# A change to a kernel

A Trainium2 kernel in raw Bass. Each change is traced through the code before it is run; then its result is given, and at the end why.

## The inputs

From the reference program:

~~~python
kernel_name = 'mk_metaformer_d2_conv_nchw512_r4_996d38'
~~~

The reference program's inputs, by name, type and shape:

~~~text
x: float32 [2, 128, 16, 16]
L0_conv_norm_w: float32 [128]
L0_conv_norm_b: float32 [128]
L0_conv_in_proj_w: float32 [512, 128]
L0_conv_conv_w: float32 [256, 1, 4]
L0_conv_conv_b: float32 [256]
L0_conv_x_proj_w: float32 [40, 256]
L0_conv_dt_proj_w: float32 [256, 8]
L0_conv_dt_proj_b: float32 [256]
L0_conv_A_log: float32 [256, 16]
L0_conv_D: float32 [256]
L0_conv_out_proj_w: float32 [128, 256]
L0_ffn_gate_w: float32 [128, 8]
L0_ffn_w1: float32 [8, 128, 512]
L0_ffn_b1: float32 [8, 512]
L0_ffn_w2: float32 [8, 512, 128]
L0_ffn_b2: float32 [8, 128]
L0_ffn_ln_g: float32 [128]
L0_ffn_ln_b: float32 [128]
L1_conv_A: float32 [16]
L1_ffn_W_gate: float32 [128, 16]
L1_ffn_W1: float32 [16, 128, 256]
L1_ffn_W2: float32 [16, 256, 128]
~~~

## The kernel

This version passes the check below. Parts that the changes do not touch are left out, as marked.

~~~python
from contextlib import ExitStack
import numpy as np
import concourse.bass as bass
from concourse import mybir
F32 = mybir.dt.float32
F32R = mybir.dt.float32r
BF16 = mybir.dt.bfloat16
ALU = mybir.AluOpType
ACT = mybir.ActivationFunctionType
AX = mybir.AxisListType
NB = 2
C = 128
H = 16
T = 256
TT = T // 128
DI = 256
DC = DI // 128
NS = 16
TAPS = 4
DTR = 8
BC = 2 * NS
PAD = 4
AHEAD = 4
EXPERTS = (8, 16)
UNITS = 16
UW = 256
UC = UW // 128
TOPK = 2
CLAMP = 10.0
RING = 2
STAGED = 4
PAIR = 2
NP = NS // PAIR
WARM_PAIR = 4
PASSES = 2 * NB
ACC = TT * UNITS
SPAN = (UNITS // EXPERTS[0], UNITS // EXPERTS[1])
C_PARTS = ((0, 1), (1, 4), (4, NP))
COLS = {}
# ... lines 40 to 42 left out
                      ("ln_b", 1), ("gate0", EXPERTS[0]), ("gate1", EXPERTS[1]), ("b1", UNITS * UC), ("dt_b", DC)):
    COLS[_name] = (_at, _at + _width)
    _at += _width
PACKED = _at
SEMS = """
x0_loaded x1_loaded params_loaded taps_loaded rows_loaded decay_loaded b2_loaded w1_0_loaded w2_0_loaded w1_1_loaded w2_1_loaded
ident_ready ones_ready pad_ready a_exp a_ready diag_ready decay_ready
pool_chain dve_chain act_chain
xt_ps var1 rstd1 var2 rstd2 xtok_ready taps_ps taps_ready wv_ps wv_ready xs_tok xs_ps xs_ready conv_ps xc_ready z_ps sz_ready
bct_ps bct_ready c_row_ready c_row_stored c0_loaded c1_loaded c2_loaded dt_ps abs_done r_done relu_done exp_dt ln_dt dt0_ready rounded dt1_ready dtx_ready
conv1_ps
b_ready dbx_done da_done h_done hc_done y_done
yz_ready o_ps var3 rstd3 var4 rstd4 rstd5 xn_tok xn_ps x_full x_hi_ready xsplit logit_ps z_sub z_tanh comb_ready
comb_ps combT_ready b2_ps
w1_hi_done w1_staged h_ready gelu_done w2_done acc_started acc_done
var6 rstd6 var7 rstd7
out_ps out_sb out_stored
""".split()
def bass_metaformer(nc, x, packed, taps, rows, w1_0, w2_0, b2, decay, w1_1, w2_1, c_rows, out):
    with ExitStack() as ctx:
        def sb(name, shape, dt=F32):
            return ctx.enter_context(nc.sbuf_tensor(name, shape, dt))
        def per_batch(name, shape, dt=F32):
            return [sb(f"{name}_{b}", shape, dt) for b in range(NB)]
        x_cm = sb("x_cm", [C, NB, T])
# ... lines 68 to 73 left out
        def col(name):
            return par[:, COLS[name][0]:COLS[name][1]]
# ... lines 76 to 95 left out
        dtx = per_batch("dtx", [128, DC, T])
        da = [sb(f"da_{p}", [128, PAIR, DC, T]) for p in range(AHEAD)]
        hs = [sb(f"hs_{p}", [128, PAIR, DC, T]) for p in range(RING)]
        cb = sb("cb", [128, NP, PAIR, T])
        taps_sb = cb[:, NP - DC:NP].rearrange("p c i t -> p c (i t)")
        hc = [sb(f"hc_{p}", [128, PAIR, DC, T]) for p in range(RING)]
        yz = dtx
        stats = per_batch("stats", [128, TT, 6])
        mv = per_batch("mv", [128, TT, 2])
        veps = per_batch("veps", [128, TT])
        rstd = per_batch("rstd", [128, TT])
        rstd_b = per_batch("rstd_b", [128, TT])
        norm_a = per_batch("norm_a", [128, TT, C])
        norm_b = per_batch("norm_b", [128, TT, C])
        t_tok = per_batch("t_tok", [128, TT, C])
        xg_tok = per_batch("xg_tok", [128, TT, C])
        x_full = per_batch("x_full", [C, T])
        x_hi = per_batch("x_hi", [C, T], F32R)
        x_lo = per_batch("x_lo", [C, T], F32R)
        mx = per_batch("mx", [128, TT])
        z_sub = [[sb(f"z_sub_{l}_{b}", [128, TT, EXPERTS[l]]) for b in range(NB)] for l in range(2)]
        z_den = [[sb(f"z_den_{l}_{b}", [128, TT, EXPERTS[l]]) for b in range(NB)] for l in range(2)]
        z_exp = [[sb(f"z_exp_{l}_{b}", [128, TT, EXPERTS[l]]) for b in range(NB)] for l in range(2)]
        prob = [[sb(f"prob_{l}_{b}", [128, TT, EXPERTS[l] + 8]) for b in range(NB)] for l in range(2)]
        left = [[sb(f"left_{l}_{b}", [128, TT, EXPERTS[l] + 8]) for b in range(NB)] for l in range(2)]
        top2 = per_batch("top2", [128, TT, 8])
        zsum = per_batch("zsum", [128, TT])
        comb8 = per_batch("comb8", [128, TT, EXPERTS[0]])
        comb = [[sb(f"comb_{l}_{b}", [128, TT, UNITS]) for b in range(NB)] for l in range(2)]
        combT = per_batch("combT", [EXPERTS[0], T])
        w1_hi = [sb(f"w1_hi_{p}", [C, UW], F32R) for p in range(STAGED)]
        w1_lo = [sb(f"w1_lo_{p}", [C, UW], F32R) for p in range(STAGED)]
        hid = [sb(f"hid_{p}", [128, UC, T]) for p in range(RING)]
        acc = [sb(f"acc_{k}", [128, TT, C]) for k in range(2 * NB)]
        out_sb = per_batch("out_sb", [C, T])
        def banks(name, n):
            return ctx.enter_context(nc.psum_tensor(name, [128, n, 512], F32))
        dbx_ps, bc_rows = banks("dbx_ps", 2 * RING), banks("bc_ps", 2)
        y_ps, m_ps = banks("y_ps", 1)[:, 0, :], banks("m_ps", 1)[:, 0, :]
        dbx = [dbx_ps[:, 2 * p:2 * p + 2, :].rearrange("p i (c t) -> p i c t", c=DC) for p in range(RING)]
        h_ps, o_ps = bc_rows, dbx_ps
        m_tok = m_ps[:, 0:T].rearrange("p (t c) -> p t c", t=TT)
        m_norm = m_ps[:, T:2 * T].rearrange("p (t c) -> p t c", t=TT)
        m_top = m_ps[:, T:T + 8 * TT].rearrange("p (t e) -> p t e", t=TT)
        y_bank = [m_ps, y_ps]
        y_sum = [a.rearrange("p (c t) -> p c t", c=DC) for a in y_bank]
        b_ps, f_ps = bc_rows[:, 0, :], bc_rows[:, 1, :]
        xt_ps = [dbx_ps[:, 0, :], dbx_ps[:, 1, :]]
        x_at = [a[:, 0:T].rearrange("p (t c) -> p t c", t=TT) for a in xt_ps]
        xs_a = [a[:, T:2 * T].rearrange("p (t c) -> p t c", t=TT) for a in xt_ps]
        xs_ps = [dbx_ps[:, 2, :], dbx_ps[:, 3, :]]
        taps_ps = conv_ps = [b_ps, f_ps]
        wv_ps = z_ps = y_ps
        dt0_ps, dt1_ps = (m_ps, y_ps), f_ps
        conv1_ps = f_ps
        bct_ps = [dbx_ps[:, 2, :], y_ps]
        warm_ps = dbx_ps[:, 3, :]
        def halves(bank):
            return bank.rearrange("p (c t) -> p c t", c=DC)
        s = {name: ctx.enter_context(nc.semaphore(name)) for name in SEMS}
        block = ctx.enter_context(nc.Block())
        before_states = {1: ["gate_out", "out_proj"], 3: ["inner_norm", "root_5"], 4: ["logits"], 5: ["softmax_e"],
                         7: ["lead"]}
        after_states = {1: ["out_norm", "root_3"], 2: ["skip_norm", "skip_stats", "root_4"], 3: ["inner_scale", "to_channel"],
                        4: ["expert_in", "logit_max"], 5: ["exp_logits", "gates"], 6: ["gates_t", "gates_tc"], 7: ["start_sum"]}
        routed = [["to_channel"], ["expert_in"], ["logits", "logit_max"], ["softmax"], ["gates"]]
        in_experts = [[], [], ["gate_out"], ["out_proj", "out_norm"], ["root_3", "skip_norm"], ["skip_stats"],
                      ["root_4", "inner_norm"], ["root_5"], ["inner_scale"]] + routed + [["gates_t", "gates_tc"],
                      ["bias2", "start_sum"]]
        mixer = [["mix_stats"], ["root_6", "mix_norm"], ["mix_add"], ["root_7", "inner_scale"]] + routed
        def between(work, end, groups, layer, b):
            plan = []
            singles = min(len(groups) + len(groups) % RING, end)
            for k in range(singles):
                plan.append((*work, k, k + 1))
                plan += [(name, layer, b) for name in (groups[k] if k < len(groups) else [])]
            return plan + ([(*work, singles, end)] if singles < end else [])
# ... lines 173 to 194 left out
        def _(sp):
# ... lines 196 to 198 left out
            sp.dma_start(par[:], packed).then_inc(s["params_loaded"], 16)
            sp.dma_start(cb[:, NP - DC:NP].rearrange("p c i t -> p (c i t)"), taps.to_broadcast([C, DC * TAPS * 128])).then_inc(s["taps_loaded"], 16)
            sp.dma_start(decay_sb[:], decay).then_inc(s["decay_loaded"], 16)
            sp.dma_start(b2_sb[:], b2).then_inc(s["b2_loaded"], 16)
            def weights(layer, i, w1_d, w2_d):
                n = EXPERTS[layer] // 2
                fw = UNITS * UW // EXPERTS[layer]
                w1_v = w1[layer][:].rearrange("c (e f) -> c e f", f=fw)
                sp.dma_start(w1_v[:, n * i:n * (i + 1), :],
                             w1_d[n * i:n * (i + 1)].rearrange("e c f -> c e f")).then_inc(s[f"w1_{layer}_loaded"], 16)
                m = UNITS * UC // 2
                sp.dma_start(w2[layer][:, m * i:m * (i + 1), :],
                             w2_d.rearrange("e (j p) c -> p (e j) c", p=128)[:, m * i:m * (i + 1), :]
                             ).then_inc(s[f"w2_{layer}_loaded"], 16)
# ... lines 213 to 233 left out
        def _(pool):
            chain = [0]
            def link(ins):
                chain[0] += 1
                ins.then_inc(s["pool_chain"], 1)
                pool.wait_ge(s["pool_chain"], chain[0])
            def rsqrt(dst, var, eps, done):
                link(nc.gpsimd.tensor_scalar(dst, var, eps, None, ALU.add))
                nc.gpsimd.tensor_tensor(dst, dst, neg_half[:, 0:1].to_broadcast(list(dst.shape)), ALU.pow).then_inc(s[done], 1)
            pool.sem_inc(s["hc_done"], RING)
            link(nc.gpsimd.memset(ident[:], 0.0))
            nc.gpsimd.affine_select(out=ident[:], in_=ident[:], compare_op=ALU.not_equal, fill=1.0, base=0,
                                    pattern=[[-1, 128]], channel_multiplier=1).then_inc(s["ident_ready"], 1)
            link(nc.gpsimd.memset(neg_half[:], -0.5))
            nc.gpsimd.memset(ones[:], 1.0).then_inc(s["ones_ready"], 1)
            nc.gpsimd.memset(xs[:, :, 0:PAD], 0.0).then_inc(s["pad_ready"], 1)
            for p in range(AHEAD):
                link(nc.gpsimd.memset(da[p][:, :, :, 0:1], 0.0))
# ... lines 252 to 255 left out
            def decay_sign():
                pool.wait_ge(s["a_exp"], 1)
                nc.gpsimd.tensor_scalar(a_neg[:], a_neg[:], -1.0, None, ALU.mult).then_inc(s["a_ready"], 1)
            def weigh(b, k, p):
                m = k + NP * b
                pool.wait_ge(s["h_done"], m + (1 + RING))
                for i, (k0, k1) in enumerate(C_PARTS):
                    if k0 <= k < k1:
                        pool.wait_ge(s[f"c{i}_loaded"], 16 * (b + 1))
                pool.wait_ge(s["y_done"], m + 1)
                nc.gpsimd.tensor_tensor(hc[p][:], hs[p][:],
                                        cb[:, k].rearrange("p i (o t) -> p i o t", o=1).to_broadcast([128, PAIR, DC, T]),
                                        ALU.mult).then_inc(s["hc_done"], 1)
            def expert_in(layer, b):
                if (layer, b) == (0, 0):
                    pool.wait_ge(s["x_hi_ready"], 1)
                    nc.gpsimd.tensor_tensor(x_lo[b][:], x_full[b][:], x_hi[b][:].bitcast(F32), ALU.subtract).then_inc(s["xsplit"], 1)
            def low_part(k, u, p):
                layer = k // NB
                pool.wait_ge(s[f"w1_{layer}_loaded"], 32)
                pool.wait_ge(s["w1_hi_done"], u + (UNITS * k + 1))
                nc.gpsimd.tensor_tensor(w1_lo[p][:], w1[layer][:, bass.ds(u * UW, UW)], w1_hi[p][:].bitcast(F32),
                                        ALU.subtract).then_inc(s["w1_staged"], 1)
            def experts(layer, b, u0, u1):
                k = NB * layer + b
                end = min(u1, UNITS - STAGED)
                if u0 < end:
                    repeat(pool, u0 + STAGED, end + STAGED, lambda u, p: low_part(k, u, p), STAGED)
                for u in range(max(u0, end), u1):
                    if k + 1 < PASSES:
                        low_part(k + 1, u + STAGED - UNITS, u % STAGED)
            def step_1():
                pool.wait_ge(s["rounded"], 1)
                pool.wait_ge(s["ln_dt"], DC + 1)
                link(nc.gpsimd.tensor_tensor(dt_l[1][:], dt_l[1][:], dt_q[1][:], ALU.subtract))
                nc.gpsimd.tensor_tensor(dt[:, :, 1, :], dt[:, :, 1, :], dt_l[1][:], ALU.add).then_inc(s["dt1_ready"], 1)
            def step_x():
                pool.wait_ge(s["dt1_ready"], 1)
                nc.gpsimd.tensor_tensor(dtx[1][:], xc[:, :, 1, :], dt[:, :, 1, :], ALU.mult).then_inc(s["dtx_ready"], 1)
            def root_5(layer, b):
                pool.wait_ge(s["rstd4"], b + 1)
                link(nc.gpsimd.tensor_tensor(veps[b][:], rstd[b][:], rstd[b][:], ALU.mult))
                link(nc.gpsimd.tensor_tensor(veps[b][:], veps[b][:], mv[b][:, :, 1], ALU.mult))
                rsqrt(rstd_b[b][:], veps[b][:], 1e-5, "rstd5")
            roots = {"x_stats": ("1", 1e-6), "x_norm": ("2", 1e-5), "root_3": ("3", 1e-5), "root_4": ("4", 1e-5),
                     "root_6": ("6", 1e-6), "root_7": ("7", 1e-5)}
            for step, *arg in plan:
                if step in roots:
                    b = arg[-1]
                    which, eps = roots[step]
                    pool.wait_ge(s["var" + which], b + 1)
                    rsqrt((rstd_b if which == "2" else rstd)[b][:], mv[b][:, :, 1], eps, "rstd" + which)
                    if (step, b) == ("x_norm", 0):
                        decay_sign()
                elif step == "root_5":
                    root_5(*arg)
                elif step == "step_1":
                    step_1()
                elif step == "step_x":
                    step_x()
                elif step == "stage":
                    low_part(0, arg[0], arg[0])
                elif step == "pair_out":
                    weigh(*arg, arg[1] % RING)
                elif step == "expert_in":
                    expert_in(*arg)
                elif step == "experts":
                    experts(*arg)
        @block.scalar
        def _(act):
            chain = [0]
            def link(ins):
                chain[0] += 1
                ins.then_inc(s["act_chain"], 1)
                act.wait_ge(s["act_chain"], chain[0])
            act.sem_inc(s["gelu_done"], RING)
            def constants():
                nc.scalar.preload_act_table_set("exp_and_others")
                act.wait_ge(s["params_loaded"], 16)
                nc.scalar.activation(a_neg[:], col("a_log"), ACT.Exp).then_inc(s["a_exp"], 1)
                nc.scalar.preload_act_table_set("silu_and_others")
                act.wait_ge(s["ident_ready"], 1)
                for c in range(DC):
                    ins = nc.scalar.activation(diag_d[:, c, :], ident[:], ACT.Identity, scale=col("d_skip")[:, c:c + 1])
                ins.then_inc(s["diag_ready"], 1)
            def rows_out():
                act.wait_ge(s["wv_ps"], 1)
                nc.scalar.activation(w_dt[:], halves(wv_ps), ACT.Copy).then_inc(s["wv_ready"], 1)
            def taps_in(c):
                act.wait_ge(s["taps_loaded"], 16)
                nc.scalar.activation(taps_ps[c], taps_sb[:, c, :], ACT.Copy).then_inc(s["taps_ps"], 1)
            def x_norm(b):
                act.wait_ge(s["var2"], b + 1)
                nc.scalar.activation(x_tok[:, TT * b:TT * (b + 1), :], x_at[b], ACT.Copy).then_inc(s["xtok_ready"], 1)
            def conv(c):
                act.wait_ge(s["conv_ps"], c + 1)
                nc.scalar.activation(xc[:, c, 0, :], conv_ps[c][:, 0:T], ACT.Silu,
                                     bias=col("conv_b")[:, c:c + 1]).then_inc(s["xc_ready"], 1)
                if c == DC - 1:
                    nc.scalar.preload_act_table_set("exp_and_others")
            def dt_bias(c):
                return col("dt_b")[:, c:c + 1]
            def softplus(b):
                if b == 0:
                    for c in range(DC):
                        act.wait_ge(s["dt_ps"], c + 1)
                        nc.scalar.activation(dt_a[0][:, c], dt0_ps[c][:, 0:T], ACT.Abs, bias=dt_bias(c)).then_inc(s["abs_done"], 1)
                        act.wait_ge(s["abs_done"], c + 1)
                        nc.scalar.activation(dt_e[0][:, c], dt_a[0][:, c], ACT.Exp, scale=-1.0).then_inc(s["exp_dt"], 1)
                    nc.scalar.preload_act_table_set("natural_log")
                    bc_copy(0)
                    for c in range(DC):
                        act.wait_ge(s["exp_dt"], c + 1)
                        nc.scalar.activation(dt_l[0][:, c], dt_e[0][:, c], ACT.Ln, bias=ones[:, 0:1]).then_inc(s["ln_dt"], 1)
                    nc.scalar.preload_act_table_set("exp_and_others")
                    return
# ... lines 372 to 378 left out
                act.wait_ge(s["abs_done"], DC + 1)
                nc.scalar.activation(dt_e[1][:], dt_a[1][:], ACT.Exp, scale=-1.0).then_inc(s["exp_dt"], 1)
                nc.scalar.preload_act_table_set("natural_log")
                act.wait_ge(s["exp_dt"], DC + 1)
                nc.scalar.activation(dt_l[1][:], dt_e[1][:], ACT.Ln, bias=ones[:, 0:1]).then_inc(s["ln_dt"], 1)
                nc.scalar.preload_act_table_set("exp_and_others")
            def bc_copy(b):
                act.wait_ge(s["bct_ps"], b + 1)
                nc.scalar.activation(c_row[:, b, :], bct_ps[b][0:NS, T:2 * T], ACT.Copy).then_inc(s["c_row_ready"], 1)
                nc.scalar.activation(b_tok[:, b], bct_ps[b][:, 0:TT * NS].rearrange("p (t r) -> p t r", t=TT),
                                     ACT.Copy).then_inc(s["bct_ready"], 1)
            def silu1():
                nc.scalar.preload_act_table_set("silu_and_others")
# ... lines 392 to 400 left out
            def decays(b, k, q):
                m = k + NP * b
                if b == 0 and k == 0:
                    act.wait_ge(s["a_ready"], 1)
                if b and k == 0:
                    act.wait_ge(s["dt1_ready"], 1)
                if m >= AHEAD:
                    act.wait_ge(s["h_done"], m + (1 + RING - AHEAD))
                for c in range(DC):
                    if b == 0 and k == 0:
                        act.wait_ge(s["dt0_ready"], c + 1)
                    for i in range(PAIR):
                        ins = nc.scalar.activation(da[q][:, i, c, 1:T], dt[:, c, b, 1:T], ACT.Exp,
                                                   scale=a_neg[:, c * NS + k * PAIR + i:c * NS + k * PAIR + i + 1])
                ins.then_inc(s["da_done"], 1)
            def pair_in(b, k):
                decays(b, k, (k + NP * b) % AHEAD)
            def stage(u):
                high_part(0, u, u)
            def exp_logits(layer, b):
                act.wait_ge(s["z_sub"], NB * layer + b + 1)
                nc.scalar.activation(z_exp[layer][b][:], z_sub[layer][b][:], ACT.Exp).then_inc(s["z_tanh"], 1)
            def expert_in(layer, b):
                k = NB * layer + b
                act.wait_ge(s["xn_ps"], k + 1)
                if layer == 0:
                    ins = nc.scalar.activation(x_full[b][:], m_ps[:, 0:T], ACT.Identity, scale=col("ln_g"), bias=col("ln_b"))
                else:
                    ins = nc.scalar.activation(x_full[b][:], m_ps[:, 0:T], ACT.Copy)
                ins.then_inc(s["x_full"], 1)
                act.wait_ge(s["x_full"], k + 1)
                nc.scalar.activation(x_hi[b][:], x_full[b][:], ACT.Copy).then_inc(s["x_hi_ready"], 1)
            def softmax(layer, b):
                act.wait_ge(s["z_sub"], NB * layer + b + 1)
                nc.scalar.activation(z_exp[layer][b][:], z_sub[layer][b][:], ACT.Tanh, scale=0.25).then_inc(s["z_tanh"], 1)
            def high_part(k, u, p):
                layer = k // NB
                act.wait_ge(s[f"w1_{layer}_loaded"], 32)
                nc.scalar.activation(w1_hi[p][:], w1[layer][:, bass.ds(u * UW, UW)], ACT.Copy).then_inc(s["w1_hi_done"], 1)
            def gelu(k, u, p):
                act.wait_ge(s["h_ready"], u + (UNITS * k + 1 + RING))
# ... lines 442 to 450 left out
            def experts(layer, b, u0, u1):
                k = NB * layer + b
                def unit(u, p):
                    gelu(k, u, p % RING)
                    high_part(k, u + STAGED, p)
                end = min(u1, UNITS - STAGED)
                if u0 < end:
                    repeat(act, u0, end, unit, STAGED)
                for u in range(max(u0, end), u1):
                    gelu(k, u, u % RING)
                    if k + 1 < PASSES:
                        high_part(k + 1, u + STAGED - UNITS, u % STAGED)
            does = {"constants": constants, "rows_out": rows_out, "taps_in": taps_in, "x_norm": x_norm, "conv": conv, "softplus": softplus,
                    "bc_copy": bc_copy, "silu1": silu1, "stage": stage,
                    "pair_in": pair_in, "exp_logits": exp_logits, "expert_in": expert_in,
                    "softmax": softmax, "experts": experts}
            for step, *arg in plan:
                if step in does:
                    does[step](*arg)
        @block.vector
        def _(dve):
            chain = [0]
            def link(ins):
                chain[0] += 1
                ins.then_inc(s["dve_chain"], 1)
                dve.wait_ge(s["dve_chain"], chain[0])
            dve.sem_inc(s["dbx_done"], RING)
            dve.sem_inc(s["h_done"], RING)
            dve.sem_inc(s["acc_done"], RING * TT)
            def statistics(n, src, stats, mv, done):
                for t in range(n):
                    ins = nc.vector.bn_stats(stats[:, t, :], src[:, t, :])
                link(ins)
                for t in range(n):
                    ins = nc.vector.bn_aggr(mv[:, t, :], stats[:, t, :])
                ins.then_inc(s[done], 1)
            def batch_statistics(b, src, done):
                statistics(TT, src, stats[b], mv[b], done)
            def normalise(n, dst, src, mv, root, root_sem, k):
                dve.wait_ge(s[root_sem], k + 1)
                for t in range(n):
                    ins = nc.vector.tensor_scalar(dst[:, t, :], src[:, t, :], mv[:, t, 0:1], root[:, t:t + 1],
                                                  ALU.subtract, ALU.mult)
                return ins
            def clamp(dst, src):
                return nc.vector.tensor_scalar(dst, src, CLAMP, -CLAMP, ALU.min, ALU.max)
            def decay_floor():
                dve.wait_ge(s["decay_loaded"], 16)
                link(nc.vector.tensor_scalar(decay_sb[:], decay_sb[:], 1e-6, None, ALU.max))
            def x_stats(b):
                dve.wait_ge(s["xt_ps"], b + 1)
                batch_statistics(b, x_at[b], "var1")
            def taps(c):
                dve.wait_ge(s["params_loaded"], 16)
                dve.wait_ge(s["taps_ps"], c + 1)
                w_in = col("in_w")[:, 128 * c:128 * (c + 1)].rearrange("p (o d) -> p o d", o=1)
                nc.vector.tensor_tensor(w_tap[:, c], w_in.to_broadcast([C, TAPS, 128]),
                                        taps_ps[c].rearrange("p (k d) -> p k d", k=TAPS), ALU.mult).then_inc(s["taps_ready"], 1)
            def x_norm(b):
                link(normalise(TT, xs_a[b], x_at[b], mv[b], rstd[b], "rstd1", b))
                link(clamp(xs_a[b], xs_a[b]))
                batch_statistics(b, xs_a[b], "var2")
            def inner_x(b):
                at = slice(TT * b, TT * (b + 1))
                dve.wait_ge(s["xtok_ready"], b + 1)
                normalise(TT, xs_b[:, at, :], xs_a[b], mv[b], rstd_b[b], "rstd2", b).then_inc(s["xs_tok"], 1)
            def in_proj(b):
                dve.wait_ge(s["xs_ps"], b + 1)
                if b == 0:
                    dve.wait_ge(s["pad_ready"], 1)
                at = xs[:, b, PAD:PAD + T]
                link(nc.vector.tensor_scalar(at, xs_ps[b][:, 0:T], col("norm_w"), col("norm_b"), ALU.mult, ALU.add))
                clamp(at, at).then_inc(s["xs_ready"], 1)
                if b:
                    decay_floor()
            def softplus(b):
                if b:
                    return
                for c in range(DC):
                    g, low, e = dt_q[0][:, c], dt_a[0][:, c], dt_e[0][:, c]
                    dve.wait_ge(s["abs_done"], c + 1)
                    nc.vector.tensor_scalar(g, dt0_ps[c][:, 0:T], col("dt_b")[:, c:c + 1], 0.0, ALU.add, ALU.max).then_inc(s["r_done"], 1)
                    dve.wait_ge(s["exp_dt"], c + 1)
                    dve.wait_ge(s["r_done"], c + 1)
# ... lines 535 to 537 left out
                    dve.wait_ge(s["ln_dt"], c + 1)
                    nc.vector.tensor_tensor(dt[:, c, 0, :], g, dt_l[0][:, c], ALU.add).then_inc(s["dt0_ready"], 1)
                dve.wait_ge(s["dt0_ready"], DC)
                link(nc.vector.tensor_tensor(dtx[0][:], xc[:, :, 0, :], dt[:, :, 0, :], ALU.mult))
            def first_rows():
                dve.wait_ge(s["xtok_ready"], NB)
                inputs(0, 0, 0)
            def rounding():
                dve.wait_ge(s["exp_dt"], DC + 1)
                dve.wait_ge(s["relu_done"], 1)
                link(nc.vector.tensor_scalar(halves(f_ps), dt_e[1][:], 1.0, 1.0, ALU.add, ALU.subtract))
                nc.vector.tensor_tensor(dt_q[1][:], halves(f_ps), dt_e[1][:], ALU.subtract).then_inc(s["rounded"], 1)
            def inputs(b, k, p):
                m = k + NP * b
                if b:
                    dve.wait_ge(s["dtx_ready"], 1)
                dve.wait_ge(s["h_done"], m + 1)
                dve.wait_ge(s["b_ready"], m + 1)
                rows = b_ps.rearrange("p (i o t) -> p i o t", i=PAIR, o=1)
                nc.vector.tensor_tensor(dbx[p], dtx[b][:].rearrange("p (o c) t -> p o c t", o=1).to_broadcast([128, PAIR, DC, T]),
                                        rows.to_broadcast([128, PAIR, DC, T]), ALU.mult).then_inc(s["dbx_done"], 1)
            def states(b, k, p):
                m = k + NP * b
                dve.wait_ge(s["dbx_done"], m + (1 + RING))
                dve.wait_ge(s["da_done"], m + 1)
                dve.wait_ge(s["hc_done"], m + 1)
                flat = (hs[p][:].rearrange("p i c t -> p (i c t)"), da[m % AHEAD][:].rearrange("p i c t -> p (i c t)"),
                        dbx_ps[:, 2 * p:2 * p + 2, :].rearrange("p i t -> p (i t)"))
                nc.vector.tensor_tensor_scan(*flat, 0.0, ALU.mult, ALU.add).then_inc(s["h_done"], 1)
            def pair_in(b, k):
                m = k + NP * b + 1
                if 1 < m < NB * NP:
                    inputs(m // NP, m % NP, m % RING)
            def pair_out(b, k):
                states(b, k, k % RING)
                if b == 0 and k == 0:
                    dve.wait_ge(s["bct_ready"], 1)
                    inputs(0, 1, 1)
            def gate_out(layer, b):
                dve.wait_ge(s["y_done"], NP * (b + 1) + RING)
                dve.wait_ge(s["sz_ready"], b + 1)
                nc.vector.tensor_tensor(yz[b][:], y_sum[b], sz[:, :, b, :], ALU.mult).then_inc(s["yz_ready"], 1)
            def out_norm(layer, b):
                dve.wait_ge(s["o_ps"], b + 1)
                link(clamp(norm_a[b][:], m_tok))
                batch_statistics(b, norm_a[b], "var3")
            def skip_norm(layer, b):
                dve.wait_ge(s["xtok_ready"], b + 1)
                link(normalise(TT, m_norm, norm_a[b], mv[b], rstd[b], "rstd3", b))
                link(clamp(m_norm, m_norm))
                link(nc.vector.tensor_tensor(t_tok[b][:], x_tok[:, TT * b:TT * (b + 1), :], m_norm, ALU.add))
            def skip_stats(layer, b):
                batch_statistics(b, t_tok[b], "var4")
            def inner_norm(layer, b):
                link(normalise(TT, m_tok, t_tok[b], mv[b], rstd[b], "rstd4", b))
            def inner_scale(layer, b):
                if layer == 0:
                    dve.wait_ge(s["rstd5"], b + 1)
                    for t in range(TT):
                        nc.vector.tensor_scalar(xg_tok[b][:, t, :], m_tok[:, t, :], rstd_b[b][:, t:t + 1], None, ALU.mult)
                    ins = nc.vector.tensor_tensor(t_tok[b][:], t_tok[b][:], m_tok, ALU.add)
                else:
                    ins = normalise(TT, xg_tok[b], acc[NB + b], mv[b], rstd[b], "rstd7", b)
                ins.then_inc(s["xn_tok"], 1)
            def expert_in(layer, b):
                if (layer, b) == (0, 0):
                    return
                dve.wait_ge(s["x_hi_ready"], NB * layer + b + 1)
                nc.vector.tensor_tensor(x_lo[b][:], x_full[b][:], x_hi[b][:].bitcast(F32), ALU.subtract).then_inc(s["xsplit"], 1)
            def logit_max(layer, b):
                wide = [128, TT, EXPERTS[layer]]
                logits = m_ps[:, 0:TT * EXPERTS[layer]].rearrange("p (t e) -> p t e", t=TT)
                dve.wait_ge(s["logit_ps"], NB * layer + b + 1)
                link(nc.vector.tensor_reduce(out=mx[b][:], in_=logits, op=ALU.max, axis=AX.X))
                nc.vector.tensor_tensor(z_sub[layer][b][:], logits,
                                        mx[b][:].rearrange("p (t o) -> p t o", o=1).to_broadcast(wide),
                                        ALU.subtract).then_inc(s["z_sub"], 1)
            def softmax(layer, b):
                n = EXPERTS[layer]
                th, den, root = z_exp[layer][b], z_den[layer][b], z_sub[layer][b]
                dve.wait_ge(s["z_tanh"], NB * layer + b + 1)
                link(nc.vector.tensor_scalar(den[:], th[:], -1.0, 1.0, ALU.mult, ALU.add))
                link(nc.vector.reciprocal(den[:], den[:]))
                link(nc.vector.scalar_tensor_tensor(root[:], th[:], 1.0, den[:], ALU.add, ALU.mult))
                link(nc.vector.tensor_tensor(th[:], root[:], root[:], ALU.mult))
                link(nc.vector.tensor_reduce(out=zsum[b][:], in_=th[:], op=ALU.add, axis=AX.X))
                link(nc.vector.reciprocal(zsum[b][:], zsum[b][:]))
                link(nc.vector.tensor_tensor(prob[layer][b][:, :, 0:n], th[:],
                                             zsum[b][:].rearrange("p (t o) -> p t o", o=1).to_broadcast([128, TT, n]), ALU.mult))
            def softmax_e(layer, b):
                n = EXPERTS[layer]
                ex = z_exp[layer][b]
                dve.wait_ge(s["z_tanh"], NB * layer + b + 1)
                link(nc.vector.tensor_reduce(out=zsum[b][:], in_=ex[:], op=ALU.add, axis=AX.X))
                link(nc.vector.reciprocal(zsum[b][:], zsum[b][:]))
                link(nc.vector.tensor_tensor(prob[layer][b][:, :, 0:n], ex[:],
                                             zsum[b][:].rearrange("p (t o) -> p t o", o=1).to_broadcast([128, TT, n]), ALU.mult))
            def gates(layer, b):
                n = EXPERTS[layer]
                pr, rest_p = prob[layer][b], left[layer][b]
                for t in range(TT):
                    ins = nc.vector.max(m_top[:, t, :], pr[:, t, :])
                link(ins)
                link(nc.vector.tensor_copy(top2[b][:, :, 0:TOPK], m_top[:, :, 0:TOPK]))
                for t in range(TT):
                    ins = nc.vector.match_replace(out=rest_p[:, t, :], in_to_replace=top2[b][:, t, :],
                                                  in_values=pr[:, t, :], imm_value=0.0)
                link(ins)
                if layer == 0:
                    nc.vector.tensor_tensor(comb8[b][:], pr[:, :, 0:n], rest_p[:, :, 0:n], ALU.subtract)
                    both = [a.rearrange("p t (e o) -> p t e o", o=1).to_broadcast([128, TT, n, UNITS // n])
                            for a in (pr[:, :, 0:n], rest_p[:, :, 0:n])]
                    nc.vector.tensor_tensor(comb[0][b][:].rearrange("p t (e o) -> p t e o", o=UNITS // n), *both,
                                            ALU.subtract).then_inc(s["comb_ready"], 1)
                else:
                    nc.vector.tensor_tensor(comb[1][b][:], pr[:, :, 0:n], rest_p[:, :, 0:n], ALU.subtract).then_inc(s["comb_ready"], 1)
            def gates_tc(layer, b):
                dve.wait_ge(s["comb_ps"], b + 1)
                nc.vector.tensor_copy(combT[b][:], m_ps[0:EXPERTS[0], 0:T]).then_inc(s["combT_ready"], 1)
            def start_sum(layer, b):
                dve.wait_ge(s["b2_ps"], b + 1)
                dve.wait_ge(s["xn_tok"], b + 1)
                nc.vector.tensor_tensor(acc[b][:], t_tok[b][:], m_tok, ALU.add).then_inc(s["acc_started"], 1)
            def experts(layer, b, u0, u1):
                k = NB * layer + b
                span = SPAN[layer]
                def unit(u, w):
                    if w % span < span - 1:
                        return
                    dve.wait_ge(s["w2_done"], u + (UNITS * k + 1 + RING))
                    for t in range(TT):
                        dve.wait_ge(s["acc_done"], u * TT + (ACC * k + (span * t if span > 1 else TT + t + 1)))
                        nc.vector.scalar_tensor_tensor(acc[k][:, t, :], o_ps[:, w // span % RING, 128 * t:128 * (t + 1)],
                                                       comb[layer][b][:, t, bass.ds(u, 1)], acc[k][:, t, :],
                                                       ALU.mult, ALU.add).then_inc(s["acc_done"], span)
                first, end = max(u0 - 1, 0), (u1 if u1 == UNITS else u1 - 1)
                if first == 0 and end > 0:
                    dve.wait_ge(s["comb_ready"], k + 1)
                    dve.wait_ge(s["acc_started"], k + 1)
                repeat(dve, first, end, unit, STAGED)
            def mix_stats(layer, b):
                dve.wait_ge(s["acc_done"], ACC * (b + 1) + RING * TT)
                batch_statistics(b, acc[b], "var6")
            def mix_norm(layer, b):
                link(normalise(TT, norm_a[b], acc[b], mv[b], rstd[b], "rstd6", b))
                for t in range(TT):
                    ins = nc.vector.tensor_tensor_scan(norm_b[b][:, t, :], decay_sb[:, t:t + 1].to_broadcast([128, C]),
                                                       norm_a[b][:, t, :], 0.0, ALU.mult, ALU.add)
                link(ins)
            def mix_add(layer, b):
                k = NB + b
                nc.vector.tensor_tensor(acc[k][:], acc[b][:], norm_b[b][:], ALU.add).then_inc(s["acc_started"], 1)
                dve.wait_ge(s["acc_started"], k + 1)
                batch_statistics(b, acc[k], "var7")
            def store(layer, b):
                dve.wait_ge(s["out_ps"], b + 1)
                nc.vector.tensor_copy(out_sb[b][:], m_ps[:, 0:T]).then_inc(s["out_sb"], 1)
            does = {"x_stats": x_stats, "x_norm": x_norm, "inner_x": inner_x, "in_proj": in_proj, "taps": taps,
                    "softplus": softplus, "first_rows": first_rows, "rounding": rounding, "pair_in": pair_in,
# ... lines 697 to 704 left out
        def _(pe):
# ... lines 706 to 708 left out
            def to_channels(dst, src):
                for t in range(TT):
                    ins = nc.tensor.transpose(dst[:, 128 * t:128 * (t + 1)], src[:, t, :], ident[:])
                return ins
            def to_tokens(dst, src):
                for t in range(TT):
                    ins = nc.tensor.transpose(dst[:, t, :], src[:, 128 * t:128 * (t + 1)], ident[:])
                return ins
            def keep_warm(sem, value, n=3):
                pe.wait_ge(s[sem], value)
                for _ in range(n):
                    nc.tensor.matmul(warm_ps[:, 0:128], ident[:], ident[:], start=True, stop=True)
            def x_stats(b):
                if b == 0:
                    keep_warm("ident_ready", 1)
                pe.wait_ge(s["ident_ready"], 1)
                pe.wait_ge(s[f"x{b}_loaded"], 16)
                to_tokens(xt_ps[b][:, 0:T].rearrange("p (t c) -> p t c", t=TT), x_cm[:, b, :]).then_inc(s["xt_ps"], 1)
            def rows_out():
                pe.wait_ge(s["rows_loaded"], 16)
                for c in range(DC):
                    ins = nc.tensor.matmul(wv_ps[:, T * c:T * (c + 1)], rows_sb[:, 128 * c:128 * (c + 1)], rows_sb[:, DI:2 * DI],
                                           start=True, stop=True)
                ins.then_inc(s["wv_ps"], 1)
                for sem, value in (("rstd1", 2), ("var2", 1)):
                    keep_warm(sem, value, 2)
            def inner_x(b):
                pe.wait_ge(s["xs_tok"], b + 1)
                to_channels(xs_ps[b][:, 0:T], xs_b[:, TT * b:TT * (b + 1), :]).then_inc(s["xs_ps"], 1)
            def tapped(bank, b, c):
                for k in range(TAPS):
                    ins = nc.tensor.matmul(bank, w_tap[:, c, k, :], xs[:, b, PAD - TAPS + 1 + k:PAD - TAPS + 1 + k + T],
                                           start=(k == 0), stop=(k == TAPS - 1))
                return ins
            def conv(c):
                pe.wait_ge(s["xs_ready"], 1)
                pe.wait_ge(s["taps_ready"], c + 1)
                tapped(conv_ps[c][:, 0:T], 0, c).then_inc(s["conv_ps"], 1)
            def conv1(c):
                pe.wait_ge(s["xs_ready"], 2)
                pe.wait_ge(s["xc_ready"], DC)
                ins = tapped(conv1_ps[:, T * c:T * (c + 1)], 1, c)
                if c == DC - 1:
                    ins.then_inc(s["conv1_ps"], 1)
# ... lines 753 to 794 left out
            def spread_b(b, k):
                pe.wait_ge(s["dbx_done"], k + (NP * b + RING))
                for i in range(PAIR):
                    n = k * PAIR + i
                    for t in range(TT):
                        ins = nc.tensor.transpose(b_ps[:, T * i + 128 * t:T * i + 128 * (t + 1)],
                                                  b_tok[:, b, t, n:n + 1].to_broadcast([128, 128]), ident[:])
                ins.then_inc(s["b_ready"], 1)
            def add(b, k, p, last=False):
                pe.wait_ge(s["hc_done"], k + (NP * b + 1 + RING))
                for i in range(PAIR):
                    ins = nc.tensor.matmul(y_bank[b], ident[:], hc[p][:, i], start=False, stop=(last and i == PAIR - 1))
                ins.then_inc(s["y_done"], 1)
            def first_rows():
                pe.wait_ge(s["bct_ready"], 1)
                spread_b(0, 0)
            def second_b():
                spread_b(0, 1)
            def first_sum():
                pe.wait_ge(s["diag_ready"], 1)
                pe.wait_ge(s["r_done"], DC)
                skip(0)
            def skip(b):
                for c in range(DC):
                    nc.tensor.matmul(y_sum[b][:, c, :], diag_d[:, c, :], xc[:, c, b, :], start=(c == 0), stop=False)
            def pair_in(b, k):
                m = k + NP * b + RING
                if m == NP:
                    pe.wait_ge(s["bct_ready"], 2)
                if m < NB * NP:
                    spread_b(m // NP, m % NP)
            def pair_out(b, k):
                if b and k == 0:
                    add(0, NP - 1, (NP - 1) % RING, last=True)
                    pe.wait_ge(s["bct_ready"], 2)
                    skip(1)
                elif k:
                    add(b, k - 1, (k - 1) % RING)
            def last_sum():
                add(NB - 1, NP - 1, (NP - 1) % RING, last=True)
            def out_proj(layer, b):
                pe.wait_ge(s["yz_ready"], b + 1)
                for t in range(TT):
                    for c in range(DC):
                        ins = nc.tensor.matmul(m_tok[:, t, :], yz[b][:, c, 128 * t:128 * (t + 1)],
                                               col("out_w")[:, 128 * c:128 * (c + 1)], start=(c == 0), stop=(c == DC - 1))
                ins.then_inc(s["o_ps"], 1)
            def to_channel(layer, b):
                pe.wait_ge(s["xn_tok"], NB * layer + b + 1)
                to_channels(m_ps[:, 0:T], xg_tok[b]).then_inc(s["xn_ps"], 1)
            def logits(layer, b):
                n = EXPERTS[layer]
                pe.wait_ge(s["x_full"], NB * layer + b + 1)
                for t in range(TT):
                    ins = nc.tensor.matmul(m_ps[:, n * t:n * (t + 1)], x_full[b][:, 128 * t:128 * (t + 1)], col(f"gate{layer}"),
                                           start=True, stop=True)
                ins.then_inc(s["logit_ps"], 1)
            def gates_t(layer, b):
                pe.wait_ge(s["comb_ready"], b + 1)
                for t in range(TT):
                    ins = nc.tensor.transpose(m_ps[0:EXPERTS[0], 128 * t:128 * (t + 1)], comb8[b][:, t, :], ident[:])
                ins.then_inc(s["comb_ps"], 1)
            def bias2(layer, b):
                pe.wait_ge(s["b2_loaded"], 16)
                pe.wait_ge(s["combT_ready"], b + 1)
                for t in range(TT):
                    ins = nc.tensor.matmul(m_tok[:, t, :], combT[b][:, 128 * t:128 * (t + 1)], b2_sb[:], start=True, stop=True)
                ins.then_inc(s["b2_ps"], 1)
# ... lines 863 to 872 left out
            def lead(layer, b):
                pe.wait_ge(s["xsplit"], 1)
                pe.wait_ge(s["w2_0_loaded"], 32)
                pe.wait_ge(s["dbx_done"], NB * NP + RING)
                pe.wait_ge(s["rounded"], 1)
                hidden(0, 0, 0)
            def experts(layer, b, u0, u1):
                k = NB * layer + b
                def output(u, w):
# ... lines 882 to 885 left out
                    if at == 0:
                        pe.wait_ge(s["acc_done"], u * TT + (ACC * k + (TT if span == 1 else 0)))
                    for t in range(TT):
                        for c in range(UC):
# ... lines 890 to 894 left out
                def unit(u, w):
                    hidden(k, u + 1, (w + 1) % STAGED)
                    if (k, u0, u1) == (0, 0, 1):
                        pe.wait_ge(s["h_done"], NB * NP - 1 + RING)
                    output(u, w)
# ... lines 900 to 913 left out
            def store_t(layer, b):
                pe.wait_ge(s["acc_done"], ACC * (NB + b + 1) + RING * TT)
                to_channels(m_ps[:, 0:T], acc[NB + b]).then_inc(s["out_ps"], 1)
# ... lines 917 to 923 left out
def repeat(engine, first, end, unit, ring=RING):
    start = min(first + -first % ring, end)
    loops = (end - start) // ring
    for u in range(first, start):
        unit(u, u % ring)
    if loops > 1:
        with engine.Fori(0, loops) as i:
            for p in range(ring):
                unit(i * ring + (start + p), p)
        start += loops * ring
    for u in range(start, end):
        unit(u, u % ring)
def kernel(x, L0_conv_norm_w, L0_conv_norm_b, L0_conv_in_proj_w, L0_conv_conv_w, L0_conv_conv_b, L0_conv_x_proj_w,
# ... lines 937 to 941 left out
    def chunks(a):
        a = np.asarray(a).reshape(-1, 128, np.asarray(a).size // np.asarray(a).shape[0])
        return a.transpose(1, 0, 2).reshape(128, -1)
# ... lines 945 to 961 left out
    ap = {name: nc.dram_tensor(name, a.shape, mybir.dt.from_np(a.dtype), kind="ExternalInput").ap()
          for name, a in arrays.items()}
    c_rows = nc.dram_tensor("c_rows", (NB, NS, T), F32, kind="Internal").ap()
    y = nc.dram_tensor("y_out", (NB, C, T), F32, kind="ExternalOutput").ap()
# ... lines 966 to 971 left out
~~~

## The check

Each version is built for the chip and then run in the instruction-level simulator with its race detector on. The run must end, and the outputs must be finite and agree with the reference within bounds. A version can fail by a data race, a semaphore race, a deadlock, NaN or inf, wrong values, a read of memory that it has not written, or a refusal by the build. The simulator fills memory that was never written with NaN and refuses most reads of bytes that still belong to an earlier tile.

## Change 1, to the kernel above

~~~diff
--- before.py
+++ after.py
@@ -52,7 +52,7 @@
 bct_ps bct_ready c_row_ready c_row_stored c0_loaded c1_loaded c2_loaded dt_ps abs_done r_done relu_done exp_dt ln_dt dt0_ready rounded dt1_ready dtx_ready
 conv1_ps
 b_ready dbx_done da_done h_done hc_done y_done
-yz_ready o_ps var3 rstd3 var4 rstd4 rstd5 xn_tok xn_ps x_full x_hi_ready xsplit logit_ps z_sub z_tanh comb_ready
+yz_ready o_ps var3 shift3 skip_scaled inner_done shift4 rstd3 var4 rstd4 rstd5 xn_tok xn_ps x_full x_hi_ready xsplit logit_ps z_sub z_tanh comb_ready
 comb_ps combT_ready b2_ps
 w1_hi_done w1_staged h_ready gelu_done w2_done acc_started acc_done
 var6 rstd6 var7 rstd7
@@ -105,6 +105,7 @@
         veps = per_batch("veps", [128, TT])
         rstd = per_batch("rstd", [128, TT])
         rstd_b = per_batch("rstd_b", [128, TT])
+        shift = sb("shift", [128, TT])
         norm_a = per_batch("norm_a", [128, TT, C])
         norm_b = per_batch("norm_b", [128, TT, C])
         t_tok = per_batch("t_tok", [128, TT, C])
@@ -117,7 +118,6 @@
         z_den = [[sb(f"z_den_{l}_{b}", [128, TT, EXPERTS[l]]) for b in range(NB)] for l in range(2)]
         z_exp = [[sb(f"z_exp_{l}_{b}", [128, TT, EXPERTS[l]]) for b in range(NB)] for l in range(2)]
         prob = [[sb(f"prob_{l}_{b}", [128, TT, EXPERTS[l] + 8]) for b in range(NB)] for l in range(2)]
-        left = [[sb(f"left_{l}_{b}", [128, TT, EXPERTS[l] + 8]) for b in range(NB)] for l in range(2)]
         top2 = per_batch("top2", [128, TT, 8])
         zsum = per_batch("zsum", [128, TT])
         comb8 = per_batch("comb8", [128, TT, EXPERTS[0]])
@@ -137,6 +137,8 @@
         m_tok = m_ps[:, 0:T].rearrange("p (t c) -> p t c", t=TT)
         m_norm = m_ps[:, T:2 * T].rearrange("p (t c) -> p t c", t=TT)
         m_top = m_ps[:, T:T + 8 * TT].rearrange("p (t e) -> p t e", t=TT)
+        m_zsum = m_ps[:, T + 32:T + 32 + TT]
+        m_left = [m_ps[:, T + 64:T + 64 + TT * (n + 8)].rearrange("p (t e) -> p t e", t=TT) for n in EXPERTS]
         y_bank = [m_ps, y_ps]
         y_sum = [a.rearrange("p (c t) -> p c t", c=DC) for a in y_bank]
         b_ps, f_ps = bc_rows[:, 0, :], bc_rows[:, 1, :]
@@ -154,7 +156,7 @@
             return bank.rearrange("p (c t) -> p c t", c=DC)
         s = {name: ctx.enter_context(nc.semaphore(name)) for name in SEMS}
         block = ctx.enter_context(nc.Block())
-        before_states = {1: ["gate_out", "out_proj"], 3: ["inner_norm", "root_5"], 4: ["logits"], 5: ["softmax_e"],
+        before_states = {1: ["gate_out", "out_proj"], 2: ["skip_scale"], 3: ["inner_norm", "root_5"], 4: ["logits"], 5: ["softmax_e"],
                          7: ["lead"]}
         after_states = {1: ["out_norm", "root_3"], 2: ["skip_norm", "skip_stats", "root_4"], 3: ["inner_scale", "to_channel"],
                         4: ["expert_in", "logit_max"], 5: ["exp_logits", "gates"], 6: ["gates_t", "gates_tc"], 7: ["start_sum"]}
@@ -292,6 +294,9 @@
             def step_x():
                 pool.wait_ge(s["dt1_ready"], 1)
                 nc.gpsimd.tensor_tensor(dtx[1][:], xc[:, :, 1, :], dt[:, :, 1, :], ALU.mult).then_inc(s["dtx_ready"], 1)
+            def shifted(k):
+                link(nc.gpsimd.tensor_tensor(shift[:], mv[0][:, :, 0], rstd[0][:], ALU.mult))
+                nc.gpsimd.tensor_scalar(shift[:], shift[:], -1.0, None, ALU.mult).then_inc(s["shift" + k], 1)
             def root_5(layer, b):
                 pool.wait_ge(s["rstd4"], b + 1)
                 link(nc.gpsimd.tensor_tensor(veps[b][:], rstd[b][:], rstd[b][:], ALU.mult))
@@ -307,6 +312,9 @@
                     rsqrt((rstd_b if which == "2" else rstd)[b][:], mv[b][:, :, 1], eps, "rstd" + which)
                     if (step, b) == ("x_norm", 0):
                         decay_sign()
+                    if b == 0 and step in ("root_3", "root_4"):
+                        pool.wait_ge(s["rstd" + which], 1)
+                        shifted(which)
                 elif step == "root_5":
                     root_5(*arg)
                 elif step == "step_1":
@@ -417,6 +425,33 @@
                 decays(b, k, (k + NP * b) % AHEAD)
             def stage(u):
                 high_part(0, u, u)
+            def skip_scale(layer, b):
+                act.wait_ge(s["shift3"], 1)
+                for t in range(TT):
+                    ins = nc.scalar.activation(m_norm[:, t, :], norm_a[b][:, t, :], ACT.Identity, scale=rstd[b][:, t:t + 1],
+                                               bias=shift[:, t:t + 1])
+                ins.then_inc(s["skip_scaled"], 1)
+            def inner_norm(layer, b):
+                if b:
+                    return
+                act.wait_ge(s["shift4"], 1)
+                for t in range(TT):
+                    ins = nc.scalar.activation(m_tok[:, t, :], t_tok[b][:, t, :], ACT.Identity, scale=rstd[b][:, t:t + 1],
+                                               bias=shift[:, t:t + 1])
+                ins.then_inc(s["inner_done"], 1)
+            def inner_scale(layer, b):
+                if layer or b:
+                    return
+                act.wait_ge(s["rstd5"], 1)
+                act.wait_ge(s["inner_done"], 1)
+                for t in range(TT):
+                    ins = nc.scalar.activation(xg_tok[b][:, t, :], m_tok[:, t, :], ACT.Identity, scale=rstd_b[b][:, t:t + 1])
+                ins.then_inc(s["xn_tok"], 1)
+            def gates_tc(layer, b):
+                if b:
+                    return
+                act.wait_ge(s["comb_ps"], 1)
+                nc.scalar.activation(combT[b][:], m_ps[0:EXPERTS[0], 0:T], ACT.Copy).then_inc(s["combT_ready"], 1)
             def exp_logits(layer, b):
                 act.wait_ge(s["z_sub"], NB * layer + b + 1)
                 nc.scalar.activation(z_exp[layer][b][:], z_sub[layer][b][:], ACT.Exp).then_inc(s["z_tanh"], 1)
@@ -462,7 +497,8 @@
                         high_part(k + 1, u + STAGED - UNITS, u % STAGED)
             does = {"constants": constants, "rows_out": rows_out, "taps_in": taps_in, "x_norm": x_norm, "conv": conv, "softplus": softplus,
                     "bc_copy": bc_copy, "silu1": silu1, "stage": stage,
-                    "pair_in": pair_in, "exp_logits": exp_logits, "expert_in": expert_in,
+                    "pair_in": pair_in, "exp_logits": exp_logits, "skip_scale": skip_scale, "inner_norm": inner_norm, "inner_scale": inner_scale,
+                    "gates_tc": gates_tc, "expert_in": expert_in,
                     "softmax": softmax, "experts": experts}
             for step, *arg in plan:
                 if step in does:
@@ -583,14 +619,22 @@
                 batch_statistics(b, norm_a[b], "var3")
             def skip_norm(layer, b):
                 dve.wait_ge(s["xtok_ready"], b + 1)
-                link(normalise(TT, m_norm, norm_a[b], mv[b], rstd[b], "rstd3", b))
+                if b:
+                    link(normalise(TT, m_norm, norm_a[b], mv[b], rstd[b], "rstd3", b))
+                else:
+                    dve.wait_ge(s["skip_scaled"], 1)
                 link(clamp(m_norm, m_norm))
                 link(nc.vector.tensor_tensor(t_tok[b][:], x_tok[:, TT * b:TT * (b + 1), :], m_norm, ALU.add))
             def skip_stats(layer, b):
                 batch_statistics(b, t_tok[b], "var4")
             def inner_norm(layer, b):
-                link(normalise(TT, m_tok, t_tok[b], mv[b], rstd[b], "rstd4", b))
+                if b:
+                    link(normalise(TT, m_tok, t_tok[b], mv[b], rstd[b], "rstd4", b))
             def inner_scale(layer, b):
+                if (layer, b) == (0, 0):
+                    dve.wait_ge(s["xn_tok"], 1)
+                    link(nc.vector.tensor_tensor(t_tok[b][:], t_tok[b][:], m_tok, ALU.add))
+                    return
                 if layer == 0:
                     dve.wait_ge(s["rstd5"], b + 1)
                     for t in range(TT):
@@ -629,12 +673,12 @@
                 ex = z_exp[layer][b]
                 dve.wait_ge(s["z_tanh"], NB * layer + b + 1)
                 link(nc.vector.tensor_reduce(out=zsum[b][:], in_=ex[:], op=ALU.add, axis=AX.X))
-                link(nc.vector.reciprocal(zsum[b][:], zsum[b][:]))
+                link(nc.vector.reciprocal(m_zsum, zsum[b][:]))
                 link(nc.vector.tensor_tensor(prob[layer][b][:, :, 0:n], ex[:],
-                                             zsum[b][:].rearrange("p (t o) -> p t o", o=1).to_broadcast([128, TT, n]), ALU.mult))
+                                             m_zsum.rearrange("p (t o) -> p t o", o=1).to_broadcast([128, TT, n]), ALU.mult))
             def gates(layer, b):
                 n = EXPERTS[layer]
-                pr, rest_p = prob[layer][b], left[layer][b]
+                pr, rest_p = prob[layer][b], m_left[layer]
                 for t in range(TT):
                     ins = nc.vector.max(m_top[:, t, :], pr[:, t, :])
                 link(ins)
@@ -652,6 +696,8 @@
                 else:
                     nc.vector.tensor_tensor(comb[1][b][:], pr[:, :, 0:n], rest_p[:, :, 0:n], ALU.subtract).then_inc(s["comb_ready"], 1)
             def gates_tc(layer, b):
+                if b == 0:
+                    return
                 dve.wait_ge(s["comb_ps"], b + 1)
                 nc.vector.tensor_copy(combT[b][:], m_ps[0:EXPERTS[0], 0:T]).then_inc(s["combT_ready"], 1)
             def start_sum(layer, b):
~~~

### Trace

1. The diff, hunk by hunk.
 - SEMS gains shift3, skip_scaled, inner_done, shift4.
 - SBUF gains one `shift` [128, TT]; the `left` buffers go.
 - `m_zsum` (m_ps columns 288:290) and `m_left` (from column 320) are new views of the m_ps bank.
 - `before_states[2]` gains skip_scale.
 - Pool gains `shifted`, called after root_3 and root_4 for b = 0.
 - ScalarE gains skip_scale, inner_norm, inner_scale and gates_tc, entered in `does`.
 - VectorE skip_norm waits on skip_scaled for b = 0, inner_norm does nothing for b = 0, and inner_scale(0,0) becomes a wait on xn_tok plus a linked add.
 - softmax_e and gates use the new PSUM views; VectorE gates_tc returns for b = 0.

2. Shapes and columns. T = 256 and TT = 2, so m_tok is 0:256, m_norm 256:512, m_top 256:272, m_zsum 288:290. `m_left[0]` spans 2*(8+8) = 32 columns, 320:352; `m_left[1]` spans 2*(16+8) = 48, 320:368. Everything lies within the 512 columns and neither m_zsum nor m_left overlaps m_top. Logits use 0:16 or 0:32.

3. Operand legality. `nc.vector.reciprocal(m_zsum, zsum[b][:])` writes fp32 to PSUM, which VectorE may do. The product reads `ex` from SBUF and m_zsum from PSUM. The subtractions read `pr` from SBUF and `rest_p` from PSUM. That is one PSUM tensor input each, inside the limit the Trainium skill gives on its PSUM page. Pool's `shifted` touches shift, mv and rstd only, all in SBUF. ScalarE reads and writes PSUM in fp32. No refusal shows.

4. Is m_left written before it is read? `match_replace(out=rest_p[:, t, :]...)` fills all n+8 columns per t, and `link(ins)` follows before the subtractions. m_zsum is linked before its use. Both are written first.

5. Can another engine use bank m_ps during gates? For (0,0), PE's gates_t waits `comb_ready` >= 1, incremented by the last VectorE read of rest_p. The unlinked comb8 subtraction precedes it on the strict FIFO VectorE queue. ScalarE's exp_logits touches only SBUF. For layer 1, the next PE write into the bank is to_channel of the next batch or store_t, behind `xn_tok` or `acc_done` from later VectorE work. These accesses are kept apart.

6. Pool `shifted("3")`. Pool waits var3 >= 1, rsqrt writes rstd[0], and `pool.wait_ge(s["rstd" + which], 1)` orders the read by `shifted`. The product is linked, then the negation increments shift3. Can VectorE overwrite mv[0] meanwhile? The next writer is skip_stats(0,0), after `dve.wait_ge(s["skip_scaled"], 1)`, which ScalarE gives only after shift3. That also orders norm_a, written before var3.

7. Is the single `shift` buffer overwritten too soon by root_4? That rewrite needs var4, which needs skip_stats, which needs skip_scaled, given by the last ScalarE instruction reading shift. In-order ScalarE completes the earlier t = 0 one too. The reuse is safe.

8. skip_scale writes m_norm. Earlier users are gate_out's read of all of m_ps and out_norm's read of m_tok, both before var3. PE's out_proj ended at o_ps. VectorE's next m_ps access waits skip_scaled. No bank meeting there.

9. ScalarE inner_norm(0,0) waits shift4 >= 1 and writes m_tok from t_tok[0]. t_tok was linked on VectorE before var4. VectorE's clamp and add on m_norm are linked as well. The write increments inner_done, and inner_scale waits `inner_done` >= 1 and `rstd5` >= 1. Pool's root_5 reads rstd and mv and writes rstd_b; no new writer joins it. Ordered.

10. ScalarE inner_scale(0,0) reads m_tok, writes xg_tok[0] and does `ins.then_inc(s["xn_tok"], 1)`, giving xn_tok = 1. Two instructions wait for that value:
 - VectorE: `dve.wait_ge(s["xn_tok"], 1)` then `tensor_tensor(t_tok[b][:], t_tok[b][:], m_tok, ALU.add)`, reading m_ps columns 0:256.
 - PE: `pe.wait_ge(s["xn_tok"], NB * layer + b + 1)`, value 1, then `to_channels(m_ps[:, 0:T], xg_tok[b])`, writing m_ps columns 0:256.
 
 Does anything put the VectorE read before the PE write? In the version before, the increment sat on the VectorE add itself, so PE started after the read. Now it sits on ScalarE.

11. Look for another edge. The plan puts inner_scale and to_channel together in `after_states[3]`. Just before them PE has only work of that pair: spread_b, waiting on dbx_done, and add, waiting on hc_done. Those counts come from VectorE or Pool work that does not follow the VectorE add in that queue. The add's own increment is `dve_chain`, through `link`, and no PE line waits on dve_chain. PE issues its first transpose once xn_tok is 1, with the add possibly not started. The two are unordered, on the same bytes and the same bank in all quadrants. The Trainium skill states that a TensorE write meeting a VectorE read in one bank × quadrant is a collision. This is a data race on every schedule, because no happens-before edge exists.

12. xn_tok with two incrementers: value 2 comes from VectorE inner_scale(0,1), queued after the VectorE wait for 1, so the order of the increments is fixed. start_sum(0,0) reads t_tok[0] on the VectorE queue after the link. No semaphore race here.

13. gates_tc on ScalarE for b = 0 waits comb_ps >= 1, reads m_ps[0:8, 0:256] and increments combT_ready; bias2 on PE waits for it before writing m_tok. VectorE's start_sum waits b2_ps. In the plan gates_t precedes gates_tc, so no cycle appears. ScalarE's Identity and Copy need no new table. No deadlock arises in steps 6 to 10, since each wait has an earlier producer.

14. Weighing. Every other move carries its ordering with it. The increment of xn_tok moved from the VectorE add to ScalarE, while the add still reads m_tok, and PE's to_channel is released by the same value. The forecast is that the race detector reports the PE transpose into m_ps[:, 0:T] against the VectorE read of m_tok, before any value could differ at the output.

Verdict before the run: it fails with a data race (chance of passing: 4 in 100).

### Result

The version failed with a data race.

~~~text
PsumBankConflict: PSUM bank conflict (core 0): PE WRITE(m_ps) and the earlier DVE READ(m_ps) both use PSUM bank 7, partitions 0-31, and nothing orders them: the earlier instruction is DVE instruction #84 and engine PE is only synchronized with DVE instructions through #82.
Prior Instruction I-1273 : DVE TensorTensor wait:S[xn_tok]>=1 out=[dt.float32@t_tok_0_set:[[256, 128], [1, 256]]] in=[dt.float32@t_tok_0_set:[[256, 128], [1, 256]], dt.float32@m_ps_set:[[512, 128], [1, 256]]] op=AluOpType.add  update:S[dve_chain]++1
Current Instruction I-2013 :  PE Matmult wait:S[xn_tok]>=1 out=[dt.float32@m_ps_set:[[512, 128], [1, 128]]] in=[dt.float32@ident_set:[[128, 128], [1, 128]], dt.float32@xg_tok_0_set:[[256, 128], [1, 128]]] start_tensor_calc=True stop_tensor_calc=True is_transpose=True tile_size=(128, 128) tile_position=(0, 0) 
~~~

## Trying a fix

Steps 10 and 11 found this: DVE #84 is the add I-1273, PE's I-2013 is `to_channel`'s first transpose, and PE knows DVE only through #82. The repair must give `xn_tok` back to the add and release that add by a second `inner_done`.

~~~diff
--- before.py
+++ after.py
@@ -447,5 +447,5 @@
                 for t in range(TT):
                     ins = nc.scalar.activation(xg_tok[b][:, t, :], m_tok[:, t, :], ACT.Identity, scale=rstd_b[b][:, t:t + 1])
-                ins.then_inc(s["xn_tok"], 1)
+                ins.then_inc(s["inner_done"], 1)
             def gates_tc(layer, b):
                 if b:
@@ -633,6 +633,6 @@
             def inner_scale(layer, b):
                 if (layer, b) == (0, 0):
-                    dve.wait_ge(s["xn_tok"], 1)
-                    link(nc.vector.tensor_tensor(t_tok[b][:], t_tok[b][:], m_tok, ALU.add))
+                    dve.wait_ge(s["inner_done"], 2)
+                    nc.vector.tensor_tensor(t_tok[b][:], t_tok[b][:], m_tok, ALU.add).then_inc(s["xn_tok"], 1)
                     return
                 if layer == 0:
~~~

The add starts after both ScalarE steps, and its completion releases `to_channel`, so `xn_tok` = 1 covers the write of `xg_tok` and the read of `m_tok`. `start_sum` already waits for `xn_tok`, which replaces the link. `inner_done` reaches 2 from ScalarE alone, with the wait for 1 between the increments. No cycle appears. The remaining risk is a later fault in `gates_tc` or the PSUM views, or rounding in the scale-and-shift form; neither looks likely. Chance of passing: 88 in 100.

The patched version passed the check.

The run confirms the order from the VectorE add to the PE transposes, in the simulator only, as the patched version was not run on a chip. The patch cures the fault: `xn_tok` now follows both the scaling and the add. "The repair must give `xn_tok` back to the add" is too strong: a PE wait on a separate semaphore raised by the add would do too. All the moved work stays on ScalarE, and the printed lines show no second place to mend.

## Why change 1 failed

The deciding rule is in the Trainium skill's PSUM page: two engines on one bank and quadrant need a semaphore order. In the kernel before the change the `t_tok` add itself carried the `xn_tok` increment, which protected its read of `m_tok`. A chip could be harmed too: that page gives a collision error, mostly with wrong read data, when the two accesses overlap in time, and here one event releases both sides. This kernel on a chip: not run.

The trace in hindsight. Steps 10 and 11 decided it, and the message gives the same pair and wait.

Step 10 is false in "Two instructions wait for that value": three printed waits take value 1, the third being `dve.wait_ge(s["xn_tok"], b + 1)` in `start_sum` for b = 0. It follows the add on the VectorE queue and adds no race. In the patched version, where the link is gone, this wait also orders the sum in `start_sum` after the add.

The patched version keeps the uses of `m_zsum`, `m_left`, `shift` and the ScalarE `gates_tc`, so its pass supports the closures in steps 2 to 8 and 13 under the simulator only. Of step 9, the part up to the scaling's waits on `inner_done` and `rstd5` stands unchanged as well.

To carry over. When a semaphore increment moves from one engine's instruction to another's, list every access that the old increment covered and every waiter it releases. A read left behind a wait on the moved increment is no longer ordered by it before the other waiters' writes to the same bytes or, in PSUM, to the same bank and quadrant; it is safe only if another edge orders the two.
